# A change to a kernel

A Trainium2 kernel in raw Bass. Each change is traced through the code before it is run; then its result is given, and at the end why.

## The inputs

From the reference program:

~~~python
kernel_name = 'mk_macaron_d1_jaxref_r8_4bf8b1'
~~~

The reference program's inputs, by name, type and shape:

~~~text
L0_attn_x: float32 [4, 512, 256]
L0_attn_Wq: float32 [256, 256]
L0_attn_bq: float32 [256]
L0_attn_Wk: float32 [256, 256]
L0_attn_bk: float32 [256]
L0_attn_Wv: float32 [256, 256]
L0_attn_bv: float32 [256]
L0_attn_Wo: float32 [256, 256]
L0_attn_bo: float32 [256]
L0_ffn_Wg: float32 [8, 256, 256]
L0_ffn_Wu: float32 [8, 256, 256]
L0_ffn_Wd: float32 [8, 256, 256]
L0_ffn_Wr: float32 [256, 8]
L0_ffn_temperature: float32 [1]
~~~

## The kernel

This version passes the check below. Parts that the changes do not touch are left out, as marked.

~~~python
import concourse.bass as bass
from concourse import mybir
from contextlib import ExitStack
F32 = mybir.dt.float32
F32R = mybir.dt.float32r
BF16 = mybir.dt.bfloat16
I32 = mybir.dt.int32
ALU = mybir.AluOpType
ACT = mybir.ActivationFunctionType
AX = mybir.AxisListType
P = 128
BATCH, T, D = 4, 512, 256
E, F = 8, 256
H = 16
HD = D // H
KT = D // P
FT = F // P
NT = BATCH * T // P
QT = T // P
EPS = 1e-5
GOLD = 0.36787944117144233
LOWER = 0.21231792754821915
UPPER = 0.5
MASKED = -1.0e30
RSQRT_SEED = float(0x5F3759DF)
CB = E * FT
NBLOCK = 2 * BATCH
NCH = NBLOCK * CB
# ... lines 29 to 35 stand in the diff
HM = P // HD
Q_PARTS = (0, 0, 0, 1, 1, 2)
K_PARTS = (0, 1, 2, 0, 1, 0)
KROWS = len(Q_PARTS) * HD
SROWS = KROWS + 2
LAYOUT = [[(0, 0, 0)], [(1, 0, 0)], [(0, 1, 0), (0, 3, 384)], [(1, 1, 0), (1, 3, 384)],
          [(0, 2, 0), (1, 2, 256)]]
WHERE = {(h, j): (k, c) for k, row in enumerate(LAYOUT) for h, j, c in row}
PB = len(LAYOUT)
# ... lines 45 to 51 stand in the diff
    return ap.bitcast(F32)
class Chain:
    def __init__(self, eng, sem):
        self.eng, self.sem, self.count = eng, sem, 0
    def __call__(self, ins):
# ... lines 57 to 150 stand in the diff
        def sb(name, shape, dt=F32):
            return ctx.enter_context(nc.sbuf_tensor(name, shape, dt))
        def sem(name):
            return ctx.enter_context(nc.semaphore(name))
        def bank(name):
# ... lines 156 to 169 stand in the diff
        wd = [sb(f"wd{i}", [P, FT, 2 * D], F32R) for i in range(NWD)]
        wa = sb("wa", [P, 4, KT, 2 * D], F32R)
        wr = sb("wr", [P, KT, 2 * E], F32R)
        temp = sb("temp", [P, 1])
# ... lines 174 to 183 stand in the diff
        rev = sb("rev", [P, QT, E])
        mask = sb("mask", [P, T], BF16)
# ... lines 186 to 188 left out
        rstd = sb("rstd", [P, NT])
# ... lines 190 to 197 left out
        wb = [sb(f"wb{i}", [P, T]) for i in range(NWB)]
        wt = sb("wt", [QT * E, P])
        z = sb("z", [P, QT, E])
        th = sb("th", [P, QT, E])
# ... lines 202 to 210 stand in the diff
        top = sb("top", [P, QT])
        sums = sb("sums", [P, 4, QT])
# ... lines 213 to 215 left out
        probs_at = nc.sbuf_base
        probs = sb("probs", [P, 2, PB, T])
        vf = sb("vf", [P, QT, H, 2 * HD])
        junk = sb("junk", [P, NA, T], BF16)
        mx = [sb(f"mx{i}", [P, GH * QT]) for i in range(2)]
# ... lines 221 to 238 stand in the diff
        wts_dram = dram("wts_rows", (NBLOCK, E, QT, P), F32)
        wd_dram = dram("wd_parts", (E, P, FT * 2 * D), F32)
        qk_dram = dram("qk_parts", (BATCH, 2 * KT, 3, P, T), BF16)
        x_in = [sem(f"x_in{b}") for b in range(BATCH)]
# ... lines 243 to 250 stand in the diff
        wb_ld = [sem(f"wb_ld{i}") for i in range(NWB)]
# ... lines 252 to 259 left out
        ra_full = sem("ra_full")
# ... lines 261 to 265 left out
        nd_done = sem("nd_done")
        te_done = sem("te_done")
# ... lines 268 to 276 left out
        qk_st = [sem(f"qk_st{i}") for i in range(2)]
# ... lines 278 to 284 left out
        def full(it):
            return USE[it] + 1
        def rbank(it):
            return ra[USE[it] % NA]
        def emptied(it):
            return ra_free[USE[it] % NA], USE[it] // NA + 1
        def loads_of(n, ring, first):
            return sum(1 for k in range(first, n + 1) if k % ring == n % ring)
        with nc.Block() as block:
            @block.tensor
            def _(pe):
# ... lines 296 to 303 stand in the diff
                        if USE[it] >= NA:
                            pe.wait_ge(ra_free[USE[it] % NA], USE[it] // NA)
                    if kind in ("g", "u"):
# ... lines 307 to 309 left out
                        if c == 0:
                            if n % CB == 0 and not s:
# ... lines 312 to 318 stand in the diff
                        w_hi, w_lo = wgu_hi[:, e, c, col:col + P], wgu_lo[:, e, c, col:col + P]
                        mm(b_, w_hi, xt_hi[q % 2][:, c, :], start=c == 0, stop=False)
                        mm(b_, w_lo, xt_hi[q % 2][:, c, :], start=False, stop=False)
                        last = mm(b_, w_hi, xt_lo[q % 2][:, c, :], start=False, stop=c == KT - 1)
                        if c == KT - 1:
                            last.then_inc(gu_full, 1)
                    if kind == "d":
                        n, i = it[1:]
                        q, k, m, f = n // CB, n % CB, n // FT, n % FT
# ... lines 328 to 334 stand in the diff
                                pe.wait_ge(x_done, 2 * q)
                        w_hi, w_lo = wd[m % NWD][:, f, 0:D], wd[m % NWD][:, f, D:2 * D]
                        b_ = dn[i // 2][:, i % 2 * D:(i % 2 + 1) * D]
# ... lines 338 to 343 left out
                    if kind in ("xt", "x"):
# ... lines 345 to 353 left out
                        last.then_inc(ra_full, 1)
                    if kind == "z":
# ... lines 356 to 362 stand in the diff
                                mm(b_, xt_hi[q % 2][:, c, tok], wr[:, c, :], start=c == 0, stop=False)
                                last = mm(b_, xt_lo[q % 2][:, c, tok], wr[:, c, :], start=False, stop=c == KT - 1)
                        last.then_inc(ra_full, 1)
                    if kind == "wt":
                        pe.wait_ge(wts_done, it[1] + 1)
# ... lines 368 to 382 stand in the diff
                        hi, lo = (x2_hi, x2_lo) if kind == "v" else (ct_hi[it[2]], ct_lo[it[2]])
                        if kind == "wo":
# ... lines 385 to 391 stand in the diff
                                mm(b_, hi[:, c, tok], w_hi, start=False, stop=False)
                                mm(b_, hi[:, c, tok], w_lo, start=False, stop=False)
                                last = mm(b_, lo[:, c, tok], w_hi, start=False, stop=c == KT - 1)
                        last.then_inc(ra_full, 1)
# ... lines 396 to 402 left out
                    if kind == "mt":
                        G = it[1] * GR + it[2]
                        pe.wait_ge(*emptied(("max", it[1], it[2], GH * QT - 1)))
                        transpose(o[0:GH * QT, 0:P], mx[G % 2][:, :]).then_inc(ra_full, 1)
# ... lines 407 to 412 stand in the diff
                            hh = 2 * pr + hp
                            last = mm(o[:, c:c + T - j * P], k_st[0:SROWS, G % NST, hh, j * P:(j + 1) * P],
                                      q_st[0:SROWS, G % NST, hh, j * P:T], start=True, stop=True)
                        last.then_inc(ra_full, 1)
# ... lines 417 to 442 left out
            def _(act):
                act.dma_start(stage_r[:, :, :], A["Wr"].rearrange("(k p) e -> p k e", p=P)).then_inc(small_in, 16)
                act.dma_start(temp[:, :], A["temp"]).then_inc(small_in, 16)
# ... lines 446 to 477 stand in the diff
                        act.wait_ge(stage_in[i], 48 * ((E + k) // NSTAGE) + 32)
# ... lines 479 to 485 stand in the diff
                            act.wait_ge(st_done, it[1] + 1)
# ... lines 487 to 493 left out
                    if kind == "xt":
                        q, m = it[1:]
                        nc.scalar.activation(xt_hi[q % 2][:, :, m * HT:(m + 1) * HT],
                                             o[:, :].rearrange("p (c t) -> p c t", c=KT),
                                             ACT.Copy).then_inc(xhi_done, 1)
                    if kind == "route" and it[2] == 0:
                        act.wait_ge(*emptied(("z", it[1])))
                        act.wait_ge(rows_done, 2)
# ... lines 502 to 510 stand in the diff
                            act.wait_ge(w_st, 16 * q)
                        nc.scalar.activation(wt[:, :], o[0:QT * E, 0:P], ACT.Copy).then_inc(freed, 1)
# ... lines 513 to 519 left out
                    if kind == "hi":
# ... lines 521 to 523 left out
                            act.wait_ge(down_done, n - NHT + 1)
# ... lines 525 to 543 stand in the diff
                        b, f, u = it[1:]
                        k = b * 8 + f * 4 + u
                        act.wait_ge(*emptied(("qk", b, f, u)))
# ... lines 547 to 553 stand in the diff
                                                   o[:, :].rearrange("p (i h c) -> p i h c", i=2, c=HD), ACT.Copy)
                        ins.then_inc(freed, 1)
                    if kind == "mt":
                        G = it[1] * GR + it[2]
# ... lines 558 to 564 stand in the diff
                            act.dma_start(q_st[KROWS + c:KROWS + c + 1, G % NST, :, :].rearrange("a h t -> a (h t)"),
# ... lines 566 to 574 stand in the diff
                        nc.scalar.activation(probs[:, r // PB, r % PB, :], o[:, :], ACT.Exp,
                                             scale=HD ** -0.5).then_inc(freed, 1)
                    if kind == "pv":
                        b, g = it[1:]
                        if b + g > 0:
                            act.wait_ge(ra_full, full(("t1", b, g - 1) if g else ("t1", b - 1, GR - 1)))
# ... lines 581 to 586 stand in the diff
            def _(dve):
                link = Chain(dve, own)
                a3 = (slice(None),) * 3
                def wide(ap):
                    return ap.unsqueeze(2).to_broadcast([P, QT, E])
# ... lines 592 to 614 left out
                def best(vals):
# ... lines 616 to 618 left out
                    link(nc.vector.tensor_reduce(out=top[:, :], in_=eq[a3], axis=AX.X, op=ALU.max))
# ... lines 620 to 633 stand in the diff
                        link(nc.vector.scalar_tensor_tensor(out=second[a3], in0=pick[a3], scalar=MASKED, in1=ndist[a3],
                                                            op0=ALU.mult, op1=ALU.add))
                    if k == 2:
                        best(second[a3])
                        link(nc.vector.tensor_tensor(eq[a3], rev[a3], wide(top[:, :]), ALU.is_equal))
# ... lines 639 to 660 stand in the diff
                            dve.wait_ge(ra_full, full(("wt", q - 1)))
# ... lines 662 to 698 stand in the diff
                        if k == 0 and kind == "rstd" and q < BATCH:
                            dve.wait_ge(x_in[b], 16)
                        if k == 0 and kind == "rstd" and q >= BATCH:
                            dve.wait_ge(*emptied(("wo", b, 0)))
# ... lines 703 to 737 left out
                    if kind == "add":
                        q = it[1]
                        b = q % BATCH
                        dve.wait_ge(down_done, CB * (q + 1))
                        for m in range(2):
                            xt = x_res[:, b * QT + 2 * m:b * QT + 2 * m + 2, :].rearrange("p i d -> p (i d)")
                            nc.vector.tensor_tensor(xt, dn[m][:, :], xt, ALU.add).then_inc(x_done, 1)
# ... lines 745 to 752 stand in the diff
                        dve.wait_ge(qk_h, k + 1)
# ... lines 754 to 758 left out
                    if kind == "ql":
# ... lines 760 to 762 left out
                        nc.vector.tensor_tensor(parts[k % 2][:, 2, :], rest[:, :], parts[k % 2][:, 1, :],
                                                ALU.subtract).then_inc(qk_l, 1)
# ... lines 765 to 770 stand in the diff
                                                       accum_out=mx[(b * GR + g) % 2][:, s:s + 1]).then_inc(freed, 1)
                    if kind == "mt":
                        dve.wait_ge(mh_done, it[1] * GR + it[2] + 1)
# ... lines 774 to 794 left out
            def _(pool):
# ... lines 796 to 809 left out
                assert chain.count == CONSTS
# ... lines 811 to 817 stand in the diff
                        m = n // FT
# ... lines 819 to 822 left out
                    if kind == "exp" and it[3] % PB == PB - 1:
                        pr = it[3] // PB
                        pool.wait_ge(*emptied(it))
                        keep_causal(probs[:, pr, :, 0:P], 5)
                        keep_causal(probs[:, pr, 2:4, 3 * P:4 * P], 2)
# ... lines 828 to 834 stand in the diff
                        sp.dma_start(x_res[:, b * QT:(b + 1) * QT, :],
                                     A["x"][b].rearrange("(i p) d -> p i d", p=P)).then_inc(x_in[b], 16)
                    if kind == "ld":
# ... lines 838 to 858 stand in the diff
                        m = it[1]
                        e = m % E
                        sp.wait_ge(wd_st[e % NWD], 16 * (e // NWD + 1))
# ... lines 862 to 883 left out
                    if kind == "st":
                        b, g = it[1:]
                        G, m = b * GR + g, g // 2
                        for i in range(2):
# ... lines 888 to 896 stand in the diff
                    if kind == "add" and it[1] >= BATCH:
# ... lines 898 to 933 left out
~~~

## The check

Each version is built for the chip and then run in the instruction-level simulator with its race detector on. The run must end, and the outputs must be finite and agree with the reference within bounds. A version can fail by a data race, a semaphore race, a deadlock, NaN or inf, wrong values, a read of memory that it has not written, or a refusal by the build. The simulator fills memory that was never written with NaN and refuses most reads of bytes that still belong to an earlier tile.

## Change 1, to the kernel above

~~~diff
--- before.py
+++ after.py
@@ -29,7 +29,7 @@
 LAG = 2
 NG, NA = 3, 3
 NHID, NHT = 3, 2
-NWB, NWD, NSTAGE, NST = 3, 3, 3, 3
+NWB, NWD, NSTAGE, NST = 2, 2, 3, 3
 GH = 4
 GR = H // GH
 HT = T // 2
@@ -45,7 +45,6 @@
 GB = 2 * PB
 MASKS = 3
 CONSTS = 9
-AHEAD = 7
 ROUTE_PIECES = 5
 RSTD_PIECES = 4
 def f32(ap):
@@ -57,94 +56,119 @@
         self.count += 1
         ins.then_inc(self.sem, 1)
         self.eng.wait_ge(self.sem, self.count)
-def attention_items(b):
-    s = [(("arstd", b, k), 1.0) for k in range(RSTD_PIECES)] + [(("aln", b, 0), 1.2), (("aln", b, 1), 1.2)]
-    for f in range(2):
-        s += [(("x", b, f), 3.0)]
-        for u in range(4):
-            s += [(("qk", b, f, u), 1.6), (("ql", b, f, u), 0.9)]
-            if f == 1 and u == 1:
-                s += [(("st", b, 0), 0.0), (("st", b, 1), 0.0)]
-            if f == 1 and u == 3:
-                s += [(("st", b, 2), 0.0)]
-        s += [(("v", b, f), 2.0)]
-    s += [(("gap",), 4.0)]
-    s += [(("max", b, 0, k), 1.0) for k in range(GH * QT)]
-    for g in range(GR):
-        nxt = [(("max", b, g + 1, k), 0.8) for k in range(GH * QT)] if g + 1 < GR else []
-        fill = nxt[:AHEAD] if nxt else [(("gap",), 0.8)] * AHEAD
-        nxt = nxt[AHEAD:]
-        s += [(("mt", b, g), 1.0)] + fill[:3]
-        s += [(("pv", b, g - 1), 2.5)] if g else []
-        s += [(("st", b, 3), 0.0)] if g == 1 else []
-        s += fill[3:5] + ([(("t1", b, g - 1), 1.2)] if g else []) + fill[5:]
-        for r in range(GB):
-            s += [(("exp", b, g, r), 1.0)] + nxt[:1]
-            nxt = nxt[1:]
-    s += [(("gap",), 3.0), (("pv", b, GR - 1), 4.0), (("t1", b, GR - 1), 3.0)]
-    s += [(("t2", b, 0), 1.5), (("t2", b, 1), 1.5), (("wo", b, 0), 2.5), (("wo", b, 1), 2.5)]
-    return s
-def prep_items(q):
-    s = [(("rstd", q, k), 0.25 * k) for k in range(RSTD_PIECES)]
-    s += [(("ln", q, 0), 1.1), (("ln", q, 1), 1.3), (("xt", q, 0), 1.7), (("xt", q, 1), 2.1), (("z", q), 2.7)]
-    s += [(("route", q, k), 3.2 + 0.5 * k) for k in range(ROUTE_PIECES)]
-    return s + [(("wt", q), 5.9)]
+M0, PERIOD = 27.1, 4.64
 def schedule():
     at = []
     def put(t, *items):
         at.extend((t, it) for it in items)
     for n in range(NCH):
         put(n, ("g", n, 0))
-        put(n + 0.17, ("g", n, 1), ("t", n))
+        put(n + 0.17, ("g", n, 1))
+        put(n + 0.18, ("t", n))
         put(n + 0.34, ("u", n, 0))
-        put(n + 0.50, ("u", n, 1), ("h", n))
+        put(n + 0.50, ("u", n, 1))
+        put(n + 0.51, ("h", n))
         for i in range(QT):
             put(n + LAG + 0.66 + 0.08 * i, ("d", n, i))
-        put(n + 1.19, ("hi", n))
-        put(n + 1.7, ("lo", n))
+        put(n + 0.85, ("hi", n))
+        put(n + 1.5, ("lo", n))
     for q in range(NBLOCK):
-        put(CB * (q + 1) + LAG - 1 + 0.94, ("add", q))
+        put(CB * (q + 1) + LAG - 1 + 0.95, ("add", q))
     for e in range(E):
         put(2 * e - 7.5 if e else -20, ("ld", e))
         put(2 * e - 3.0 if e else -8.6, ("sg", e))
-        put(2 * e - 2.02 if e else -8.0, ("sd", e))
-        put(2 * e - 1.9, ("wds", e))
+        put(2 * e + 0.05 if e >= NWD else 2 * e - 2.02, ("sd", e))
+        put(2 * e + 0.2, ("wds", e))
     for k in range(2):
-        put(2 * (E + k) - 7.5, ("la", k))
-        put(2 * (E + k) - 3.0, ("sa", k))
-    put(-21, ("ldx", 0))
-    put(-6.0, ("ldx", 1))
-    put(-1.0, ("ldx", 2))
-    put(3.0, ("ldx", 3))
+        put(2 * (E + k) - 5.5, ("la", k))
+        put(2 * (E + k) - 1.0, ("sa", k))
+    for b, t in enumerate((-21, -6.0, -1.0, 3.0)):
+        put(t, ("ldx", b))
+    wt_at = {0: 1.0}
+    put(-9.4, ("small",))
+    put(-9.3, ("ln", 0, 0), ("ln", 0, 1))
+    put(-9.2, ("xt", 0, 0), ("xt", 0, 1))
+    put(-8.3, ("z", 0))
+    put(1.0, ("wt", 0))
     for k in range(RSTD_PIECES):
         put(-9.5, ("rstd", 0, k))
-    put(-9.4, ("ln", 0, 0), ("ln", 0, 1))
-    put(-9.3, ("xt", 0, 0), ("xt", 0, 1))
-    put(-8.3, ("z", 0))
     for k in range(ROUTE_PIECES):
         put(-7.9 + 0.1 * k, ("route", 0, k))
-    put(1.15, ("wt", 0))
-    wt_at = {0: 1.15}
     for q in range(1, NBLOCK):
-        start = CB * (q - 1) + {6: 7.5, 7: 7.8}.get(q, 4.0)
-        for it, dt in prep_items(q):
-            put(start + dt, it)
-        wt_at[q] = start + 5.9
-    for n in range(NBLOCK * E):
-        put(max(2 * n - 4.0, wt_at[n // E] + 0.05), ("wb", n))
-        if n >= E:
-            put(2 * n - 2.04, ("wdl", n))
-    first, span = 17.95, 21.4
+        start = CB * (q - 1) + {4: 2.2, 6: 6.8, 7: 7.8}.get(q, 5.0)
+        for k in range(RSTD_PIECES):
+            put(start + 0.25 * k, ("rstd", q, k))
+        put(start + 1.2, ("ln", q, 0))
+        put(start + 1.4, ("ln", q, 1))
+        put(start + 2.0, ("xt", q, 0))
+        put(start + 2.4, ("xt", q, 1))
+        put(start + 3.0, ("z", q))
+        for k in range(ROUTE_PIECES):
+            put(start + 3.75 + 0.35 * k, ("route", q, k))
+        wt_at[q] = start + 5.8
+        put(wt_at[q], ("wt", q))
+    for m in range(NBLOCK * E):
+        put(max(2 * m - 1.7, wt_at[m // E] + 0.35), ("wb", m))
+        if m >= E:
+            put(2 * m + 0.1, ("wdl", m))
     for b in range(BATCH):
-        items = attention_items(b)
-        total = sum(w for _, w in items)
-        done = 0.0
-        for it, w in items:
-            put(first + span * (b + done / total) + 0.005, it)
-            done += w
-    order = [it for _, it in sorted(at, key=lambda x: x[0]) if it[0] != "gap"]
-    assert len(set(order)) == len(order)
-    return order
+        meet = [M0 + PERIOD * (b * GR + g) for g in range(GR + 1)]
+        head = meet[0] - (10.2 if b else 7.65)
+        for k in range(RSTD_PIECES):
+            put(head - 1.4 + 0.25 * k, ("arstd", b, k))
+        put(head - 0.4, ("aln", b, 0))
+        put(head - 0.2, ("aln", b, 1))
+        for f in range(2):
+            put(head + 2.3 * f, ("x", b, f))
+            for u in range(4):
+                put(head + 2.3 * f + 0.5 + 0.4 * u, ("qk", b, f, u))
+                put(head + 2.3 * f + 0.7 + 0.4 * u, ("ql", b, f, u))
+        for f in range(2):
+            put(meet[0] + 1.0 + 0.5 * f if b else head + 4.4 + 0.5 * f, ("v", b, f))
+        for g in range(GR):
+            loads = (head + 3.9, head + 4.0, head + 4.7, meet[2] - 1.5)
+            put(max(loads[g], meet[g - 1] - 1.5 if g else 0), ("st", b, g))
+            for k in range(GH * QT):
+                put(meet[g] - PERIOD + 0.15 + 0.27 * k if b + g else meet[0] - 2.1 + 0.115 * k, ("max", b, g, k))
+            put(meet[g], ("mt", b, g))
+            put(meet[g] + 0.35, ("mx", b, g))
+            for r in range(GB):
+                put(meet[g] + 1.1 + 0.33 * r, ("exp", b, g, r))
+            put(meet[g + 1] + 0.45, ("pv", b, g))
+            put(meet[g + 1] + 1.3, ("t1", b, g))
+        for p in range(2):
+            put(meet[GR] + 2.4 + 0.2 * p, ("t2", b, p))
+            put(meet[GR] + 3.0 + 0.5 * p, ("wo", b, p))
+    assert len({it for _, it in at}) == len(at)
+    return spaced({it: t for t, it in at})
+def spaced(t):
+    follower = {"qk": "ql", "mt": "mx"}
+    moved = True
+    while moved:
+        moved = False
+        uses = sorted((it for it in t if it[0] in RING), key=lambda it: t[it])
+        for before, it in zip(uses, uses[NA:]):
+            left = t[before] + DELAY[LAST[before[0]]][before[0]] + 0.01
+            if t[it] < left:
+                if it[0] in follower:
+                    t[(follower[it[0]],) + it[1:]] += left - t[it]
+                t[it] = left
+                moved = True
+                break
+    return [(x, it) for it, x in t.items()]
+DELAY = {
+    "act": {"t": 0.19, "hi": 0.34, "xt": 0.12, "x": 0.12, "route": -0.25, "wt": 0.08, "qk": 0.14, "ql": 0.16, "v": 0.45,
+            "max": 0.0, "mt": 0.08, "exp": 0.06, "pv": 0.48, "t2": 0.12},
+    "dve": {"t": 0.32, "h": 0.19, "add": 0.07, "xt": 0.25, "x": 0.25, "z": 0.38, "qk": 0.26, "ql": 0.26, "max": 0.05,
+            "mt": 0.2, "t1": 0.12, "t2": 0.24, "wo": 0.4},
+    "pool": {"exp": 0.2},
+    "sp": {"wt": 0.2, "ql": 0.4, "add": 0.3},
+}
+def order_of(at, engine):
+    late = DELAY.get(engine, {})
+    return [it for _, it in sorted(((t + late.get(it[0], 0.0), it) for t, it in at), key=lambda x: x[0])]
+LAST = {k: "act" for k in ("wt", "v", "exp", "pv")} | {
+    k: "dve" for k in ("xt", "x", "z", "qk", "max", "mt", "t1", "t2", "wo")}
 RING = ("xt", "z", "wt", "x", "qk", "v", "max", "mt", "exp", "pv", "t1", "t2", "wo")
 def build(nc, A, out):
     with ExitStack() as ctx:
@@ -156,14 +180,16 @@
             return ctx.enter_context(nc.psum_tensor(name, [P, 512], F32))
         def dram(name, shape, dt):
             return nc.dram_tensor(name, shape, dt, kind="Internal").ap()
-        ORDER = schedule()
-        USE = {it: k for k, it in enumerate(it for it in ORDER if it[0] in RING)}
+        at = schedule()
+        PE_ORDER, ACT_ORDER, DVE_ORDER, POOL_ORDER, SP_ORDER = (
+            order_of(at, e) for e in ("pe", "act", "dve", "pool", "sp"))
+        USE = {it: k for k, it in enumerate(it for it in PE_ORDER if it[0] in RING)}
         XN_BEFORE, latest = {}, {}
-        for it in ORDER:
-            if it[0] in ("ln", "aln") and it[2] in latest:
-                XN_BEFORE[it] = latest[it[2]]
-            if it[0] in ("xt", "x"):
-                latest[it[2]] = it
+        for it in ACT_ORDER:
+            if it[0] in ("ln", "aln"):
+                if it[2] in latest:
+                    XN_BEFORE[it] = latest[it[2]]
+                latest[it[2]] = ("xt" if it[0] == "ln" else "x",) + it[1:]
         x_res = sb("x_res", [P, NT, D])
         wgu_hi = sb("wgu_hi", [P, E, KT, 2 * F], F32R)
         wgu_lo = sb("wgu_lo", [P, E, KT, 2 * F], F32R)
@@ -174,10 +200,7 @@
         half_rt = sb("half_rt", [P, 1])
         bq = sb("bq", [P, KT])
         bk = sb("bk", [P, KT])
-        rows_in = sb("rows_in", [2, 2, D])
-        rows_hi = sb("rows_hi", [2, 2, D], F32R)
         rows = sb("rows", [2, 2, D], F32R)
-        ones_f = sb("ones_f", [2, P])
         ones = sb("ones", [2, P], F32R)
         sel = sb("sel", [2, 1])
         ident = sb("ident", [P, P])
@@ -202,9 +225,7 @@
         inh = sb("inh", [P, QT, E])
         zone = sb("zone", [P, QT, E])
         ndist = sb("ndist", [P, QT, E])
-        texp = sb("texp", [P, 2, QT, E])
-        rnum = sb("rnum", [P, 2, QT, E])
-        rden = sb("rden", [P, 2, QT, E])
+        near = sb("near", [P, 2, QT, E])
         eq = sb("eq", [P, QT, E])
         pick = sb("pick", [P, QT, E])
         second = sb("second", [P, QT, E])
@@ -221,18 +242,21 @@
         mp = sb("mp", [GH * QT, 2, P], BF16)
         cx = sb("cx", [P, T])
         rec = sb("rec", [P, QT * GH])
-        cn_at = nc.sbuf_base
         cn = sb("cn", [P, QT, D])
+        x2_at = nc.sbuf_base
+        x2_hi = sb("x2_hi", [P, KT, T], F32R)
+        x2_lo = sb("x2_lo", [P, KT, T], F32R)
+        parts = [sb(f"parts{i}", [P, 3, HT], BF16) for i in range(2)]
+        rest = sb("rest", [P, HT])
         def over(name, shape, dt, at):
             return nc.alloc_sbuf_tensor_at(name, shape, dt, offset=at)
-        x2_hi = over("x2_hi", [P, KT, HT], F32R, cn_at)
-        x2_lo = over("x2_lo", [P, KT, HT], F32R, cn_at + 2048)
+        ct_hi = [over(f"ct_hi{i}", [P, KT, HT], F32R, x2_at + 2048 * i) for i in range(2)]
+        ct_lo = [over(f"ct_lo{i}", [P, KT, HT], F32R, x2_at + 4096 + 2048 * i) for i in range(2)]
         stage = [over(f"stage{i}", [P, KT, 3 * D], F32, probs_at + 6144 * i) for i in range(NSTAGE)]
-        stage_r = over("stage_r", [P, KT, E], F32, probs_at + 6144 * NSTAGE)
-        parts = [over(f"parts{i}", [P, 3, HT], BF16, probs_at + 1536 * i) for i in range(2)]
-        ct_hi = [over(f"ct_hi{i}", [P, KT, HT], F32R, probs_at + 6144 + 4096 * i) for i in range(2)]
-        ct_lo = [over(f"ct_lo{i}", [P, KT, HT], F32R, probs_at + 8192 + 4096 * i) for i in range(2)]
-        rest = over("rest", [P, HT], F32, probs_at + 3072)
+        stage_r = over("stage_r", [P, KT, E], F32, x2_at + 5120)
+        rows_in = over("rows_in", [2, 2, D], F32, x2_at)
+        rows_hi = over("rows_hi", [2, 2, D], F32R, x2_at + 2048)
+        ones_f = over("ones_f", [2, P], F32, x2_at + 4096)
         gu = [bank(f"gu{i}") for i in range(NG)]
         dn = [bank(f"dn{i}") for i in range(2)]
         ra = [bank(f"ra{i}") for i in range(NA)]
@@ -243,8 +267,14 @@
         small_in = sem("small_in")
         stage_in = [sem(f"stage_in{i}") for i in range(NSTAGE)]
         consts = sem("consts")
-        split_hi = sem("split_hi")
-        split_lo = sem("split_lo")
+        g_hi = sem("g_hi")
+        g_lo = sem("g_lo")
+        d_hi = sem("d_hi")
+        d_lo = sem("d_lo")
+        a_hi = sem("a_hi")
+        a_lo = sem("a_lo")
+        r_hi = sem("r_hi")
+        r_lo = sem("r_lo")
         rows_done = sem("rows_done")
         wd_st = [sem(f"wd_st{i}") for i in range(NWD)]
         wd_ld = [sem(f"wd_ld{i}") for i in range(NWD)]
@@ -296,8 +326,8 @@
                 mm = nc.tensor.matmul
                 def transpose(o, in_):
                     return nc.tensor.transpose(o, in_, ident[:, :])
-                pe.wait_ge(consts, CONSTS)
-                for it in ORDER:
+                pe.wait_ge(consts, 2)
+                for it in PE_ORDER:
                     kind = it[0]
                     if kind in RING:
                         o = rbank(it)
@@ -312,7 +342,7 @@
                                 pe.wait_ge(*emptied(("xt", q, 0)))
                                 pe.wait_ge(*emptied(("xt", q, 1)))
                             if q == 0 and f == 0 and not s:
-                                pe.wait_ge(split_lo, 2 * e + 2)
+                                pe.wait_ge(g_lo, e + 1)
                             if k >= NG:
                                 pe.wait_ge(gu_free, k - NG + 1)
                         b_, col = gu[k % NG][:, :], s * F + f * P
@@ -328,7 +358,7 @@
                         if i == 0:
                             pe.wait_ge(lo_done, n + 1)
                             if f == 0 and q == 0:
-                                pe.wait_ge(split_lo, 2 * m + 3)
+                                pe.wait_ge(d_lo, m + 1)
                             if f == 0 and q > 0:
                                 pe.wait_ge(wd_ld[m % NWD], 16 * loads_of(m, NWD, E))
                             if k == 0 and q > 0:
@@ -356,7 +386,7 @@
                         q = it[1]
                         pe.wait_ge(*emptied(("xt", q, 0)))
                         pe.wait_ge(*emptied(("xt", q, 1)))
-                        pe.wait_ge(split_lo, 1)
+                        pe.wait_ge(r_lo, 1)
                         for i in range(QT):
                             b_, tok = o[:, i * 2 * E:(i + 1) * 2 * E], slice(i * P, (i + 1) * P)
                             for c in range(KT):
@@ -368,15 +398,15 @@
                         transpose(o[0:QT * E, 0:P], wts[:, :, :].rearrange("p e i -> p (e i)")).then_inc(ra_full, 1)
                     if kind == "qk":
                         b, f, u = it[1:]
-                        m, w = u // 2, u % 2
+                        m, w, tok = u // 2, u % 2, slice(f * HT, (f + 1) * HT)
                         if u == 0:
                             pe.wait_ge(*emptied(("x", b, f)))
-                            pe.wait_ge(split_lo, 1 + 2 * E + 2)
+                            pe.wait_ge(a_lo, 2)
                         for c in range(KT):
                             w_hi, w_lo = (wa[:, w, c, s * D + m * P:s * D + (m + 1) * P] for s in range(2))
-                            mm(o[:, 0:HT], w_hi, x2_hi[:, c, :], start=c == 0, stop=False)
-                            mm(o[:, 0:HT], w_hi, x2_lo[:, c, :], start=False, stop=False)
-                            last = mm(o[:, 0:HT], w_lo, x2_hi[:, c, :], start=False, stop=c == KT - 1)
+                            mm(o[:, 0:HT], w_hi, x2_hi[:, c, tok], start=c == 0, stop=False)
+                            mm(o[:, 0:HT], w_hi, x2_lo[:, c, tok], start=False, stop=False)
+                            last = mm(o[:, 0:HT], w_lo, x2_hi[:, c, tok], start=False, stop=c == KT - 1)
                         last.then_inc(ra_full, 1)
                     if kind in ("v", "wo"):
                         w = 2 if kind == "v" else 3
@@ -385,7 +415,8 @@
                             pe.wait_ge(*emptied(("t2",) + it[1:]))
                         pe.wait_ge(rows_done, 2)
                         for i in range(2):
-                            b_, tok = o[:, i * D:(i + 1) * D], slice(i * P, (i + 1) * P)
+                            first = it[2] * HT if kind == "v" else 0
+                            b_, tok = o[:, i * D:(i + 1) * D], slice(first + i * P, first + (i + 1) * P)
                             mm(b_, ones[:, :], rows[:, w - 2, :], start=True, stop=False)
                             for c in range(KT):
                                 w_hi, w_lo = wa[:, w, c, 0:D], wa[:, w, c, D:2 * D]
@@ -407,6 +438,8 @@
                     if kind == "exp":
                         b, g, r = it[1:]
                         G, pr = b * GR + g, r // PB
+                        if r == 0 and G == 0:
+                            pe.wait_ge(consts, CONSTS)
                         if r == 0:
                             pe.wait_ge(mx_ld[G % NST], 32 * (G // NST + 1))
                         for hp, j, c in LAYOUT[r % PB]:
@@ -446,32 +479,33 @@
                 act.dma_start(bq[:, :], A["bq"]).then_inc(small_in, 16)
                 act.dma_start(bk[:, :], A["bk"]).then_inc(small_in, 16)
                 act.dma_start(rows_in[:, :, :], A["rows"]).then_inc(small_in, 16)
-                act.wait_ge(small_in, 80)
-                nc.scalar.activation(wr[:, :, 0:E], stage_r[:, :, :], ACT.Copy).then_inc(split_hi, 1)
-                nc.scalar.activation(rows_hi[:, :, :], rows_in[:, :, :], ACT.Copy).then_inc(split_hi, 1)
-                act.wait_ge(consts, CONSTS)
-                nc.scalar.activation(ones[:, :], ones_f[:, :], ACT.Copy).then_inc(rows_done, 1)
                 def normalise(dst, t):
                     return nc.scalar.activation(dst, x_res[:, t, :], ACT.Identity, scale=rstd[:, t:t + 1],
                                                 bias=shift[:, t:t + 1])
-                for it in ORDER:
+                for it in ACT_ORDER:
                     kind = it[0]
                     if kind in RING:
                         o, freed = rbank(it), ra_free[USE[it] % NA]
                     if kind in ("xt", "wt", "x", "qk", "v", "mt", "exp", "pv", "t2"):
                         act.wait_ge(ra_full, full(it))
+                    if kind == "small":
+                        act.wait_ge(small_in, 80)
+                        nc.scalar.activation(wr[:, :, 0:E], stage_r[:, :, :], ACT.Copy).then_inc(r_hi, 1)
+                        nc.scalar.activation(rows_hi[:, :, :], rows_in[:, :, :], ACT.Copy).then_inc(r_hi, 1)
+                        act.wait_ge(consts, 3)
+                        nc.scalar.activation(ones[:, :], ones_f[:, :], ACT.Copy).then_inc(rows_done, 1)
                     if kind == "sg":
                         e = it[1]
                         act.wait_ge(stage_in[e % NSTAGE], 48 * (e // NSTAGE + 1))
                         nc.scalar.activation(wgu_hi[:, e, :, :], stage[e % NSTAGE][:, :, 0:2 * F],
-                                             ACT.Copy).then_inc(split_hi, 1)
+                                             ACT.Copy).then_inc(g_hi, 1)
                     if kind == "sd":
                         e = it[1]
                         if e >= NWD:
                             act.wait_ge(down_done, FT * (e - NWD + 1))
                             act.wait_ge(wd_st[e % NWD], 16 * (e // NWD))
                         nc.scalar.activation(wd[e % NWD][:, :, 0:D], stage[e % NSTAGE][:, :, 2 * F:2 * F + D],
-                                             ACT.Copy).then_inc(split_hi, 1)
+                                             ACT.Copy).then_inc(d_hi, 1)
                     if kind == "sa":
                         k = it[1]
                         i = (E + k) % NSTAGE
@@ -479,7 +513,7 @@
                         for w in range(2):
                             ins = nc.scalar.activation(wa[:, 2 * k + w, :, 0:D], stage[i][:, :, w * D:(w + 1) * D],
                                                        ACT.Copy)
-                        ins.then_inc(split_hi, 1)
+                        ins.then_inc(a_hi, 1)
                     if kind in ("ln", "aln"):
                         b, m = it[1] % BATCH, it[2]
                         if kind == "ln":
@@ -502,9 +536,8 @@
                         nc.scalar.activation(th[:, :, :], z[:, :, :], ACT.Tanh, scale=half_rt[:, 0:1]).then_inc(th_done, 1)
                     if kind == "route" and it[2] == 1:
                         act.wait_ge(nd_done, it[1] + 1)
-                        nc.scalar.activation(texp[:, 0, :, :], ndist[:, :, :], ACT.Tanh, scale=5.0)
-                        nc.scalar.activation(texp[:, 1, :, :], ndist[:, :, :], ACT.Tanh,
-                                             scale=1.0 / 0.6).then_inc(te_done, 1)
+                        nc.scalar.activation(near[:, 0, :, :], ndist[:, :, :], ACT.Exp, scale=1.0 / 0.1)
+                        nc.scalar.activation(near[:, 1, :, :], ndist[:, :, :], ACT.Exp, scale=1.0 / 0.3).then_inc(te_done, 1)
                     if kind == "wt":
                         q = it[1]
                         if q > 0:
@@ -525,19 +558,15 @@
                         nc.scalar.activation(ht_hi[n % NHT][:, :], hid[n % NHID][:, :], ACT.Copy).then_inc(hi_done, 1)
                     if kind == "x":
                         b, f = it[1:]
-                        if f == 1:
-                            act.wait_ge(ra_full, full(("v", b, 0)))
-                        if f == 0 and b > 0:
-                            act.wait_ge(ra_full, full(("t2", b - 1, 1)))
-                        nc.scalar.activation(x2_hi[:, :, :], o[:, :].rearrange("p (c t) -> p c t", c=KT),
+                        if f == 0 and b > 1:
+                            act.wait_ge(ra_full, full(("wo", b - 2, 1)))
+                        nc.scalar.activation(x2_hi[:, :, f * HT:(f + 1) * HT], o[:, :].rearrange("p (c t) -> p c t", c=KT),
                                              ACT.Copy).then_inc(x2hi_done, 1)
                     if kind == "qk":
                         b, f, u = it[1:]
                         k, bias = b * 8 + f * 4 + u, (bq, bk)[u % 2]
                         if k >= 2:
                             act.wait_ge(qk_st[k % 2], 16 * (k // 2))
-                        if b > 0 and f == 0 and u < 2:
-                            act.wait_ge(ra_full, full(("pv", b - 1, GR - 1)))
                         nc.scalar.activation(parts[k % 2][:, 0, :], o[:, 0:HT], ACT.Identity,
                                              bias=bias[:, u // 2:u // 2 + 1]).then_inc(qk_h, 1)
                     if kind == "ql":
@@ -547,7 +576,7 @@
                         nc.scalar.activation(parts[k % 2][:, 1, :], rest[:, :], ACT.Copy).then_inc(qk_m, 1)
                     if kind == "v":
                         b, f = it[1:]
-                        act.wait_ge(consts, CONSTS)
+                        act.wait_ge(consts, 8)
                         if b > 0:
                             act.wait_ge(ra_full, full(("pv", b - 1, GR - 1)))
                         ins = nc.scalar.activation(vf[:, 2 * f:2 * f + 2, :, 0:HD],
@@ -558,7 +587,9 @@
                         if G > 0:
                             act.wait_ge(mx_ld[(G - 1) % NST], 32 * ((G - 1) // NST + 1))
                         nc.scalar.activation(mp[:, 0, :], o[0:GH * QT, 0:P], ACT.Copy).then_inc(mh_done, 1)
-                        act.wait_ge(*emptied(it))
+                    if kind == "mx":
+                        G = it[1] * GR + it[2]
+                        act.wait_ge(*emptied(("mt",) + it[1:]))
                         if G >= NST:
                             act.wait_ge(ra_full, full(("exp", (G - NST) // GR, (G - NST) % GR, GB - 1)))
                         for c in range(2):
@@ -566,9 +597,6 @@
                                           mp[:, c, :]).then_inc(mx_ld[G % NST], 16)
                     if kind == "exp":
                         b, g, r = it[1:]
-                        if r == 0 and g == 0:
-                            for i in range(2):
-                                act.wait_ge(qk_st[i], 16 * (4 * b + 4))
                         if r == 0 and b + g > 0:
                             prev = ("pv", b, g - 1) if g else ("pv", b - 1, GR - 1)
                             act.wait_ge(ra_full, full(prev))
@@ -581,6 +609,8 @@
                         nc.scalar.activation(cx[:, :], o[:, :], ACT.Copy).then_inc(freed, 1)
                     if kind == "t2":
                         b, p = it[1:]
+                        if p == 0 and b + 1 < BATCH:
+                            act.wait_ge(ra_full, full(("v", b + 1, 1)))
                         nc.scalar.activation(ct_hi[p][:, :, :], o[:, :].rearrange("p (c t) -> p c t", c=KT),
                                              ACT.Copy).then_inc(chi_done, 1)
             @block.vector
@@ -620,14 +650,12 @@
                 def route_piece(q, k):
                     if k == 0:
                         dve.wait_ge(th_done, q + 1)
-                        link(nc.vector.tensor_scalar(inh[a3], th[a3], 0.5, 0.5, ALU.mult, ALU.add))
-                        link(nc.vector.tensor_scalar(zone[a3], inh[a3], UPPER, None, ALU.is_le))
-                        link(nc.vector.scalar_tensor_tensor(out=zone[a3], in0=inh[a3], scalar=LOWER, in1=zone[a3],
-                                                            op0=ALU.is_ge, op1=ALU.mult))
-                        link(nc.vector.tensor_scalar(inh[a3], inh[a3], GOLD, None, ALU.subtract))
+                        nc.vector.tensor_scalar(inh[a3], th[a3], 0.5, 0.5 - GOLD, ALU.mult, ALU.add)
+                        link(nc.vector.tensor_scalar(zone[a3], th[a3], 2.0 * UPPER - 1.0, None, ALU.is_le))
                         nc.vector.scalar_tensor_tensor(out=ndist[a3], in0=inh[a3], scalar=-1.0, in1=inh[a3],
                                                        op0=ALU.mult, op1=ALU.min).then_inc(nd_done, 1)
-                        dve.wait_ge(nd_done, q + 1)
+                        link(nc.vector.scalar_tensor_tensor(out=zone[a3], in0=th[a3], scalar=2.0 * LOWER - 1.0, in1=zone[a3],
+                                                            op0=ALU.is_ge, op1=ALU.mult))
                     if k == 1:
                         best(ndist[a3])
                         link(nc.vector.tensor_tensor(pick[a3], rev[a3], wide(top[:, :]), ALU.is_equal))
@@ -639,22 +667,15 @@
                         link(nc.vector.tensor_tensor(pick[a3], pick[a3], eq[a3], ALU.add))
                     if k == 3:
                         dve.wait_ge(te_done, q + 1)
-                        nc.vector.tensor_scalar(rnum[:, :, :, :], texp[:, :, :, :], 1.0, None, ALU.add)
-                        link(nc.vector.tensor_scalar(rden[:, :, :, :], texp[:, :, :, :], -1.0, 1.0, ALU.mult, ALU.add))
-                        link(nc.vector.reciprocal(rden[:, :, :, :], rden[:, :, :, :]))
-                        link(nc.vector.tensor_tensor(rnum[:, :, :, :], rnum[:, :, :, :], rden[:, :, :, :], ALU.mult))
-                        nc.vector.tensor_tensor(zone[a3], rnum[:, 0, :, :], zone[a3], ALU.mult)
-                        link(nc.vector.tensor_tensor(pick[a3], rnum[:, 1, :, :], pick[a3], ALU.mult))
-                        nc.vector.tensor_reduce(out=sums[:, 0, :], in_=zone[a3], axis=AX.X, op=ALU.add)
-                        link(nc.vector.tensor_reduce(out=sums[:, 1, :], in_=pick[a3], axis=AX.X, op=ALU.add))
+                        nc.vector.tensor_tensor(near[:, 0, :, :], near[:, 0, :, :], zone[a3], ALU.mult)
+                        link(nc.vector.tensor_tensor(near[:, 1, :, :], near[:, 1, :, :], pick[a3], ALU.mult))
+                        link(nc.vector.tensor_reduce(out=sums[:, 0:2, :], in_=near[:, :, :, :], axis=AX.X, op=ALU.add))
+                        link(nc.vector.tensor_scalar(sums[:, 2, :], sums[:, 0, :], 1e-8, None, ALU.is_lt))
                     if k == 4:
-                        link(nc.vector.tensor_scalar(sums[:, 1, :], sums[:, 1, :], 1e-8, None, ALU.max))
-                        link(nc.vector.reciprocal(sums[:, 1, :], sums[:, 1, :]))
-                        link(nc.vector.scalar_tensor_tensor(out=sums[:, 2, :], in0=sums[:, 0, :], scalar=1e-8,
-                                                            in1=sums[:, 1, :], op0=ALU.is_lt, op1=ALU.mult))
-                        link(nc.vector.tensor_tensor(pick[a3], pick[a3], wide(sums[:, 2, :]), ALU.mult))
-                        link(nc.vector.tensor_tensor(zone[a3], zone[a3], pick[a3], ALU.add))
-                        link(nc.vector.tensor_reduce(out=sums[:, 3, :], in_=zone[a3], axis=AX.X, op=ALU.add))
+                        nc.vector.tensor_tensor(pick[a3], near[:, 1, :, :], wide(sums[:, 2, :]), ALU.mult)
+                        link(nc.vector.tensor_tensor(sums[:, 3, :], sums[:, 1, :], sums[:, 2, :], ALU.mult))
+                        nc.vector.tensor_tensor(zone[a3], near[:, 0, :, :], pick[a3], ALU.add)
+                        link(nc.vector.tensor_tensor(sums[:, 3, :], sums[:, 3, :], sums[:, 0, :], ALU.add))
                         link(nc.vector.tensor_scalar(sums[:, 3, :], sums[:, 3, :], 1e-8, None, ALU.max))
                         link(nc.vector.reciprocal(sums[:, 3, :], sums[:, 3, :]))
                         if q > 0:
@@ -662,37 +683,38 @@
                         nc.vector.scalar_tensor_tensor(out=wts[:, :, :].rearrange("p e i -> p i e"), in0=zone[a3],
                                                        scalar=0.25, in1=wide(sums[:, 3, :]), op0=ALU.mult,
                                                        op1=ALU.mult).then_inc(wts_done, 1)
-                dve.wait_ge(split_hi, 1)
-                nc.vector.tensor_tensor(wr[:, :, E:2 * E], stage_r[:, :, :], f32(wr[:, :, 0:E]),
-                                        ALU.subtract).then_inc(split_lo, 1)
-                dve.wait_ge(split_hi, 2)
-                dve.wait_ge(consts, CONSTS)
-                link(nc.vector.scalar_tensor_tensor(out=rows[:, :, :], in0=f32(rows_hi[:, :, :]), scalar=sel[:, 0:1],
-                                                    in1=rows_in[:, :, :], op0=ALU.mult, op1=ALU.add))
-                link(nc.vector.reciprocal(half_rt[:, :], temp[:, :]))
-                nc.vector.tensor_scalar(half_rt[:, :], half_rt[:, :], 0.5, None, ALU.mult).then_inc(rows_done, 1)
-                for it in ORDER:
+                for it in DVE_ORDER:
                     kind = it[0]
                     if kind in RING:
                         o, freed = rbank(it), ra_free[USE[it] % NA]
+                    if kind == "small":
+                        dve.wait_ge(r_hi, 1)
+                        nc.vector.tensor_tensor(wr[:, :, E:2 * E], stage_r[:, :, :], f32(wr[:, :, 0:E]),
+                                                ALU.subtract).then_inc(r_lo, 1)
+                        dve.wait_ge(r_hi, 2)
+                        dve.wait_ge(consts, 5)
+                        link(nc.vector.scalar_tensor_tensor(out=rows[:, :, :], in0=f32(rows_hi[:, :, :]), scalar=sel[:, 0:1],
+                                                            in1=rows_in[:, :, :], op0=ALU.mult, op1=ALU.add))
+                        link(nc.vector.reciprocal(half_rt[:, :], temp[:, :]))
+                        nc.vector.tensor_scalar(half_rt[:, :], half_rt[:, :], 0.5, None, ALU.mult).then_inc(rows_done, 1)
                     if kind == "sg":
                         e = it[1]
-                        dve.wait_ge(split_hi, 2 * e + 3)
+                        dve.wait_ge(g_hi, e + 1)
                         nc.vector.tensor_tensor(wgu_lo[:, e, :, :], stage[e % NSTAGE][:, :, 0:2 * F],
-                                                f32(wgu_hi[:, e, :, :]), ALU.subtract).then_inc(split_lo, 1)
+                                                f32(wgu_hi[:, e, :, :]), ALU.subtract).then_inc(g_lo, 1)
                     if kind == "sd":
                         e = it[1]
-                        dve.wait_ge(split_hi, 2 * e + 4)
+                        dve.wait_ge(d_hi, e + 1)
                         nc.vector.tensor_tensor(wd[e % NWD][:, :, D:2 * D], stage[e % NSTAGE][:, :, 2 * F:2 * F + D],
-                                                f32(wd[e % NWD][:, :, 0:D]), ALU.subtract).then_inc(split_lo, 1)
+                                                f32(wd[e % NWD][:, :, 0:D]), ALU.subtract).then_inc(d_lo, 1)
                     if kind == "sa":
                         k = it[1]
                         i = (E + k) % NSTAGE
-                        dve.wait_ge(split_hi, 2 * E + 3 + k)
+                        dve.wait_ge(a_hi, k + 1)
                         for w in range(2):
                             ins = nc.vector.tensor_tensor(wa[:, 2 * k + w, :, D:2 * D], stage[i][:, :, w * D:(w + 1) * D],
                                                           f32(wa[:, 2 * k + w, :, 0:D]), ALU.subtract)
-                        ins.then_inc(split_lo, 1)
+                        ins.then_inc(a_lo, 1)
                     if kind in ("rstd", "arstd"):
                         q, k = it[1:]
                         b = q % BATCH
@@ -745,8 +767,9 @@
                     if kind == "x":
                         b, f = it[1:]
                         dve.wait_ge(x2hi_done, 2 * b + f + 1)
-                        nc.vector.tensor_tensor(x2_lo[:, :, :], o[:, :].rearrange("p (c t) -> p c t", c=KT),
-                                                f32(x2_hi[:, :, :]), ALU.subtract).then_inc(freed, 1)
+                        half = slice(f * HT, (f + 1) * HT)
+                        nc.vector.tensor_tensor(x2_lo[:, :, half], o[:, :].rearrange("p (c t) -> p c t", c=KT),
+                                                f32(x2_hi[:, :, half]), ALU.subtract).then_inc(freed, 1)
                     if kind == "qk":
                         b, f, u = it[1:]
                         k, bias = b * 8 + f * 4 + u, (bq, bk)[u % 2]
@@ -765,6 +788,8 @@
                     if kind == "max":
                         b, g, s = it[1:]
                         w = (s % QT + 1) * P
+                        if b + g + s == 0:
+                            dve.wait_ge(consts, 7)
                         dve.wait_ge(ra_full, full(it))
                         nc.vector.tensor_tensor_reduce(out=junk[:, USE[it] % NA, 0:w], in0=o[:, 0:w], in1=mask[:, T - w:T], scale=1.0,
                                                        scalar=-3.0e38, op0=ALU.add, op1=ALU.max,
@@ -811,7 +836,7 @@
                 def keep_causal(view, n):
                     nc.gpsimd.affine_select(out=view, in_=view, compare_op=ALU.is_ge, fill=0.0, base=0,
                                             pattern=[[0, n], [1, P]], channel_multiplier=-1).then_inc(mk_done, 1)
-                for it in ORDER:
+                for it in POOL_ORDER:
                     kind = it[0]
                     if kind == "hi":
                         n = it[1]
@@ -828,7 +853,7 @@
                         keep_causal(probs[:, pr, 4:5, 2 * P:3 * P], 1)
             @block.sync
             def _(sp):
-                for it in ORDER:
+                for it in SP_ORDER:
                     kind = it[0]
                     if kind == "ldx":
                         b = it[1]
@@ -838,21 +863,23 @@
                         e = it[1]
                         i = e % NSTAGE
                         if e >= NSTAGE:
-                            sp.wait_ge(split_lo, 2 * (e - NSTAGE) + 3)
+                            sp.wait_ge(g_lo, e - NSTAGE + 1)
+                            sp.wait_ge(d_lo, e - NSTAGE + 1)
                         for w, name in enumerate(("Wg", "Wu", "Wd")):
                             sp.dma_start(stage[i][:, :, w * D:(w + 1) * D],
                                          A[name][e].rearrange("(k p) f -> p k f", p=P)).then_inc(stage_in[i], 16)
                     if kind == "la":
                         k = it[1]
                         i = (E + k) % NSTAGE
-                        sp.wait_ge(split_lo, 2 * (E + k - NSTAGE) + 3)
+                        sp.wait_ge(g_lo, E + k - NSTAGE + 1)
+                        sp.wait_ge(d_lo, E + k - NSTAGE + 1)
                         for w in range(2):
                             sp.dma_start(stage[i][:, :, w * D:(w + 1) * D],
                                          A[("WqT", "WkT", "WvT", "WoT")[2 * k + w]].rearrange("(k p) o -> p k o", p=P)
                                          ).then_inc(stage_in[i], 16)
                     if kind == "wds":
                         e = it[1]
-                        sp.wait_ge(split_lo, 2 * e + 3)
+                        sp.wait_ge(d_lo, e + 1)
                         sp.dma_start(wd_dram[e], f32(wd[e % NWD][:, :, :]).rearrange("p f d -> p (f d)")
                                      ).then_inc(wd_st[e % NWD], 16)
                     if kind == "wdl":
@@ -888,9 +915,9 @@
                             sp.wait_ge(qk_st[i], 16 * (4 * b + 3 + m))
                         if G >= NST:
                             sp.wait_ge(ra_full, full(("exp", (G - NST) // GR, (G - NST) % GR, GB - 1)))
+                        heads = slice(g % 2 * GH * HD, (g % 2 + 1) * GH * HD)
                         for w, (stack, parts_of) in enumerate(((q_st, Q_PARTS), (k_st, K_PARTS))):
                             for j, part in enumerate(parts_of):
-                                heads = slice(g % 2 * GH * HD, (g % 2 + 1) * GH * HD)
                                 sp.dma_start(stack[j * HD:(j + 1) * HD, G % NST, :, :],
                                              qk_dram[b, 2 * m + w, part][heads, :].rearrange("(h f) t -> f h t", f=HD)
                                              ).then_inc(st_ld[G % NST], 16)
~~~

### Trace

1. The diff by hunk.
   - Constants: `NWB`, `NWD` go from 3 to 2; `AHEAD` is removed.
   - `schedule()` is rewritten around `M0, PERIOD = 27.1, 4.64`. `spaced`, `DELAY`, `order_of`, `LAST` are new, and each engine now walks its own order.
   - `build`: `USE` follows `PE_ORDER`; `XN_BEFORE` follows `ACT_ORDER`.
   - SBUF: `texp`, `rnum`, `rden` become `near`. `x2_hi`, `x2_lo`, `parts`, `rest` get their own bytes. `ct_*`, `stage_r`, `rows_in`, `rows_hi`, `ones_f` are laid over x2.
   - Semaphores: `split_hi/lo` split into `g_`, `d_`, `a_`, `r_`.
   - PE: new waits on those, lower `consts` counts, token slices for x2.
   - ACT: `small`, `mx` items; waits moved in `x`, `qk`, `exp`, `t2`.
   - DVE: shorter routing, `small` item, a `consts` wait in `max`.
   - Pool and SP: own orders; `ld`, `la`, `wds` wait on `g_lo`, `d_lo`.

2. Space. Added: x2 8192, `parts` 3072, `rest` 1024, `near` 256, in all 12544 bytes. Removed: one `wb` 2048, one `wd` 2*512*4 = 4096, `rows_in` 2048, `rows_hi` 2048, `ones_f` 512, three route tiles 768, in all 11520. Growth is about 1 KiB; the total cannot be formed from the printed lines.

3. Overlays at start-up. `rows_in` covers x2 bytes 0 to 2047, `rows_hi` 2048 to 4095, `ones_f` 4096 to 4607, `stage_r` 5120 to 5183. They are disjoint. The first x2 write is `("x", 0, 0)` near 19.45, while `small` is at -9.4. ACT reaches `x` behind `ra_full` of `wt`, which PE issues after `wts_done`, which DVE gives after its `small` item. Does anything still read them? No; that chain closes it.

4. x2 against ct. ct_hi[0], ct_hi[1] fill the 4096 bytes of `x2_hi`, and the lo pair fills `x2_lo`. `t2(b, 0)` writes at meet[4]+2.4 and waits `full(("v", b + 1, 1))`, placed by PE at the same base+1.5. `x(b, 0)` for b > 1 waits `full(("wo", b - 2, 1))`. `x(1, 0)` at 35.46 follows ACT's own `v(0, 1)` near 24.8, which waited for its matmuls. The halves f = 0 and 1 are disjoint, so the removed `v` wait is not missed.

5. Stage ring. `ld(5)` at 2.5 waits `d_lo` >= 3, i.e. `sd(2)` at 4.05, which needs `down_done` >= 2 and `wd_st[0]` >= 16. `wds(0)` is at 0.2 on SP and `wb(0)` at 1.35, both ahead of `ld(5)`. The middle trip `ld(7)` at 6.5 needs `sd(4)`; that needs `wds(2)` at 4.2 and `wb(2)` at 2.3, both earlier. `la(1)` at 12.5 needs 7 counts, from `sd(6)` at 12.05. No cycle there.

6. Removed `qk_st` wait in `exp` and `pv` wait in `qk`: both guarded `parts` lying over `probs`. `parts` no longer lies there. `stage` still does, and PE's `a_lo` >= 2 before `qk` covers it.

7. Routing values. tanh(5n) turned into (1+t)/(1-t) equals exp(10n), matching scale 1/0.1; tanh(n/0.6) gives exp(n/0.3). `th <= 0` is inh <= 0.5. Normalising by `sums[3]` cancels the dropped reciprocal whenever the zone sum is negligible.

8. Per-engine order against waits that an engine satisfies itself. DVE runs items at t + DELAY["dve"]. First phase: `arstd(0, 0)` is at 27.1-7.65-1.4 = 18.05, while DVE's `add(0)` is at 17.95+0.07 = 18.02, so it is ahead. b = 1: `arstd` at 34.06, `add(1)` at 34.02, ahead by 0.04.

9. Second phase: does `rstd(q, 0)` come after `wo(q-4, 0)` on DVE? The lines are `if k == 0 and kind == "rstd" and q >= BATCH:` and `dve.wait_ge(*emptied(("wo", b, 0)))`. `emptied` names `ra_free` at count USE//3+1. `LAST` gives "wo" as "dve", and `wo` is absent from ACT's list of items that wait on `ra_full`. The body of DVE's `wo` is left out; `LAST` and the DVE delay 0.4 show who frees the bank, and the Trainium skill's PSUM page bars GpSimd and DMA from it.
   - q = 4: `rstd` at 48+2.2 = 50.2. wo(0,0) is at 45.66+3.0+0.4 = 49.06 on DVE. Ahead.
   - q = 5: 64+5 = 69. wo(1,0) at 64.22+3.4 = 67.62. Ahead.
   - q = 6: 80+6.8 = 86.8. wo(2,0) at 82.78+3.4 = 86.18. Ahead.
   - q = 7: 16*6+7.8 = 103.8. meet[4] for b = 3 is 27.1+4.64*16 = 101.34, so wo(3,0) is at 104.34 for PE and 104.74 for DVE. It comes after.

10. Can `spaced` repair the order? It only raises times of `RING` items and the followers `ql`, `mx`. `rstd` is neither, so it stays at 103.8 and `wo` can only go later.

11. Can another increment meet the wait? The count for wo(3,0)'s bank includes the release of that very use, which comes from the DVE item behind the wait. DVE executes its stream in program order, so it stands at `rstd(7, 0)` for ever. PE may fill the `wo` bank, but it is never emptied. ACT's `rstd`-dependent items, `h` on DVE and the rest of blocks 6 and 7 then starve. This holds on every timing.

12. Remaining: `wt(7)` on SP at 109.8 precedes `wb(56)` at 110.3; `x` and `qk` slices agree in shape with `x2`. `mx` on ACT waits the DVE release of `mt`, at meet+0.2 against meet+0.35, with `mh_done` given before. No earlier fault shows in the printed lines.

13. Weighing: the overlays and new semaphores close. The order in step 9 is a certain self-wait of the Vector queue at block 7. The forecast is a deadlock.

Verdict before the run: it deadlocks (chance of passing: 5 in 100).

### Result

The version deadlocked.

~~~text
DeadlockException: Deadlock detected!
simulate(): machine quiescent with 5 timeline(s) still parked — deadlock:
  Core 0: DVE waits for an instruction of its own.
  Core 0: DVE is stuck at I-10031 (EventSemaphore, just before kernel.py:627): ra_free2 (Sem135) is 184 and must be >= 185. DVE I-10078 (TensorTensor, kernel.py:818) would add 1, but comes 30 instructions after this wait, on the same engine; 1 more instruction would add to it.
  Core 0: ACT is stuck at I-7482 (EventSemaphore, just before kernel.py:483): st_done (Sem136) is 7 and must be >= 8. DVE I-10073 (TensorScalarPtr, kernel.py:643) would add 1, but comes 27 instructions after I-10031, where DVE is stuck.
  Core 0: PE is stuck at I-5168 (EventSemaphore, just before kernel.py:420): ra_free0 (Sem133) is 184 and must be >= 185. DVE I-10036 (TensorTensor, kernel.py:812) would add 1, but comes 4 instructions after I-10031, where DVE is stuck; 2 more instructions would add to it.
  Core 0: SP is stuck at I-11525 (DMACopy, kernel.py:892): down_done (Sem130) is 102 and must be >= 104. PE I-5216 (Matmult, kernel.py:371) would add 1, but comes 45 instructions after I-5168, where PE is stuck; 25 more instructions would add to it.
  Core 0: PL is stuck at I-10772 (EventSemaphore, just before kernel.py:847): gu_free (Sem125) is 208 and must be >= 210. DVE I-10060 (TensorScalarPtr, kernel.py:747) would add 1, but comes 20 instructions after I-10031, where DVE is stuck; 47 more instructions would add to it.
~~~

## Trying a fix

Step 9 found it: DVE waits at I-10031 for ra_free2 to reach 185, while its own `wo(3, 0)`, due at 104.74, follows `rstd(7, 0)` at 103.8. Block 7 needs a start past that release; 9.0 gives 105.0. The other starts in that dictionary already clear their `wo` items.

~~~diff
--- before.py
+++ after.py
@@ -96,5 +96,5 @@
         put(-7.9 + 0.1 * k, ("route", 0, k))
     for q in range(1, NBLOCK):
-        start = CB * (q - 1) + {4: 2.2, 6: 6.8, 7: 7.8}.get(q, 5.0)
+        start = CB * (q - 1) + {4: 2.2, 6: 6.8, 7: 9.0}.get(q, 5.0)
         for k in range(RSTD_PIECES):
             put(start + 0.25 * k, ("rstd", q, k))
~~~

`rstd(7, 0)` at 105.0 now follows `wo(3, 0)` at 104.74, and `rstd(7, 2)` at 105.5 follows `wo(3, 1)` at 105.24. The block's preparation keeps its inner spacing: `wt(7)` is at 110.8, its SP item at 111.0 and `wb(56)` at 111.15, before `g(112, 0)` at 112 and DVE's `h(112)` at 112.7. No count or space changes. The remaining risk is a fault after block 6 that the deadlock hid. Chance of passing: 86 in 100.

The patched version deadlocked.

~~~text
DeadlockException: Deadlock detected!
simulate(): machine quiescent with 19 timeline(s) still parked — deadlock:
  Core 0: DVE waits for an instruction of its own.
  Core 0: DVE is stuck at I-10045 (BNStats, kernel.py:627): ra_free0 (Sem133) is 185 and must be >= 186. DVE I-10049 (TensorTensor, kernel.py:818) would add 1, but comes 3 instructions after this wait, on the same engine; 1 more instruction would add to it.
  Core 0: ACT is stuck at I-7488 (EventSemaphore, just before kernel.py:558): hw_done (Sem127) is 105 and must be >= 106. PL I-10776 (TensorTensor, kernel.py:84
~~~

### A second try, on top of the first

The first cause holds, but the patch fell short: it assumed that `wo(3, 1)` is first needed at `rstd(7, 2)`. DVE has passed the ra_free2 wait and stops at I-10045, a BNStats needing ra_free0 at 186. I-10049, which would add to it, comes later on DVE. In the patched order `rstd(7, 0)` is at 105.0, `wo(3, 1)` at 101.34 + 3.5 + 0.4 = 105.24 and `rstd(7, 1)` at 105.25, so only piece 0 precedes that release. A left-out line likely makes piece 0 wait for both `wo` halves. ACT's hw_done at 105 is likely a consequence; the message is cut after it. Block 7 must start after 105.24; 9.4 gives 105.4. Blocks 4, 5 and 6 start at 50.2, 69 and 86.8, after their second halves at 49.56, 68.12 and 86.68.

~~~diff
--- before.py
+++ after.py
@@ -96,5 +96,5 @@
         put(-7.9 + 0.1 * k, ("route", 0, k))
     for q in range(1, NBLOCK):
-        start = CB * (q - 1) + {4: 2.2, 6: 6.8, 7: 9.0}.get(q, 5.0)
+        start = CB * (q - 1) + {4: 2.2, 6: 6.8, 7: 9.4}.get(q, 5.0)
         for k in range(RSTD_PIECES):
             put(start + 0.25 * k, ("rstd", q, k))
~~~

All pieces of `rstd(7)` now follow both halves of `wo(3)` on DVE, wherever the second wait stands. The preparation still closes in time: `wt(7)` at 111.2, its SP item at 111.4 and `wb(56)` at 111.55, before `g(112, 0)` at 112 and `h(112)` at 112.7. No count or byte changes. What remains is a later fault in block 7, which neither run reached, and the unseen end of the message. Chance of passing: 88 in 100.

The patched version passed the check.

The run confirms that 9.4 cures the fault: both halves of `wo(3)` now precede `rstd(7, 0)` on Vector. It was not run on a chip. That piece 0 waits for both halves rests on a left-out line, and the first try's 9.0 rested on a wrong guess about it. The patch gives up some lead of block 7's preparation over `g(112, 0)`. Block 6 clears its second half by only 0.12, so it is the next place to watch.

## Why change 1 failed

An in-order engine cannot pass a wait that only a later instruction of its own queue can meet. The rule comes from the code and the message; the Trainium skill's PSUM page calls the VectorE queue strict FIFO, so a chip would hang too.

Before the change all engines walked one `ORDER`, and its attention items ended at 17.95 + 4 · 21.4 = 103.55, ahead of `rstd(7, 0)` at 103.8. The rewritten `schedule()` moved `wo(3, 0)` and `wo(3, 1)` past that time. The start has to clear the later of the two halves, not only the one whose wait is printed.

The trace in hindsight. The forecast was right. Step 9 decided it, and step 10 rightly ruled out a rescue by `spaced`. Step 9 compared only `wo(q-4, 0)`, the half whose wait is printed; the first try's run showed that the second half binds as well.

Step 11 is false in "PE may fill the `wo` bank, but it is never emptied". PE's `wo` waits for `emptied(("t2",) + it[1:])`, and Vector's `t2(3, 0)` at 103.98 is also behind the wait, so the bank is never filled.

Step 9 rested on the left-out `wo` body for who releases the bank; the message's TensorTensor on DVE agrees. The start-up stage ring of step 5 did not deadlock, and the patched version shows no fault in the overlays.

To carry over. When per-engine orders are sorted from hand-set times, compare, for every block and up to the last, each wait's time with that of the same engine's item that satisfies it, and where such items come in halves, with every half that is waited for; here only q = 7 was inverted.
